# A change to a kernel

A Trainium2 kernel in Tile for eight cores. Each change is traced through the code before it is run; then its result is given, and at the end why.

## The inputs

From the reference program:

~~~python
kernel_name = 'mk_prb_d1_jaxref_r4_2d4126'
~~~

The reference program's inputs, by name, type and shape, before any split over the cores:

~~~text
L0_attn_x: bfloat16 [8, 512, 256]
L0_attn_W_q: bfloat16 [256, 256]
L0_attn_b_q: bfloat16 [256]
L0_attn_W_k: bfloat16 [256, 256]
L0_attn_b_k: bfloat16 [256]
L0_attn_W_v: bfloat16 [256, 256]
L0_attn_b_v: bfloat16 [256]
L0_attn_W_o: bfloat16 [256, 256]
L0_attn_b_o: bfloat16 [256]
L0_attn_rel_k_table: bfloat16 [5, 16]
L0_attn_rel_v_table: bfloat16 [5, 16]
L0_ffn_W_r: bfloat16 [256, 256]
L0_ffn_W_k: bfloat16 [256, 256]
L0_ffn_W_v: bfloat16 [256, 256]
L0_ffn_mu_r: bfloat16 [256]
L0_ffn_mu_k: bfloat16 [256]
~~~

## The kernel

This version passes the check below.

~~~python
import math
import ml_dtypes
import numpy as np
import concourse.replica_groups as rg
from concourse import bass, mybir
from concourse.libnrt import PhysicalAddress
ET = mybir.EngineType
AF = mybir.ActivationFunctionType
ALU = mybir.AluOpType
BF = mybir.dt.bfloat16
F32 = mybir.dt.float32
NCORES = 8
NJ = 4
LIMIT = 41472.0
ORDER = """
warm bn0 mab ag0 sq0 bn1 rc0 ag1 xn0 sq1 tbl tr0 rc1 xn1 eT0 tr1 bn2 mask KB1 bn3 K0 xb0 eT1 Q0 ag3 ag2 eK0 K1
rs2 qA0 QB1 Q1 eK1 qB0 D0 eQ1 D1 SC0 vb qA1 V0 xn3 E0 qB1 xb1 SC1 xn2 misc eV0 tr2 qf0 E1 SC2 emisc eT2 R QB2
pdA1 KB2 M0 E2 Q2 gR pdA0 SC3 eQ2 wtr M1 E3 SC4 abr0 K2 sQ1 dgA abr1 E4 rvd xb2 eK2 SC5 AV0 M3 abrs AV1 E5 wtk
pdB1 rr00 qA2 rr01 sk1 peA abk0 qB2 rr10 abk1 th0 rr11 pdB0 M5 abks pem SC6 sk0 th1 sQ0 SC7 ma0 E6 kk00 ma1
xb3 kk01 E7 dgB mm1 ek0 SC8 V2 peB E8 M7 SC9 eV2 gmm E9 SC10 M4 gr1 M8 kk10 mm0 E10 kk11 SC11 ek1 M9 wtv M6
E11 md0 ewv SC12 nr0 gtr kv1 nm0 E12 M2 ma2 SC13 eF1 AV4 AV3 E13 mm2 SC14 ma3 ot0 gr2 AV5 AV2 E14 md1 mm3 ifV
kv0 nr1 SC15 eO0 pz0 M12 SC16 nm1 E15 eF0 pj0 AV8 AV11 E16 AV7 M13 yo0 AV6 SC17 X0 ot1 AV9 E17 M16 AV10 eO1
md2 SC18 nr2 pz1 pj1 nm2 M17 E18 SC19 yo1 ot2 pz2 AV13 X1 eO2 E19 AV12 AV18 pj2 AV14 AV15 yo2 md30 AV17 X2
md31 nr30 AV19 nm30 AV16 nr31 nm31 ot30 pz3 eO30 ot31 eO31 pj30 pj31 yo3 X3
"""
NC_ = 128 + 8 + 2 + 2
def input_shard_spec():
    return {"L0_attn_x": (("core_a", "core_b", "hbm"), None, None)}
def _consts():
    c = np.zeros((128, NC_), np.float32)
    p = np.arange(128)
    c[p, p] = 1.0
    c[p, 128 + p // 16] = 1.0
    c[:, 136] = (p // 16) % 2 == 0
    c[:, 137] = (p // 16) % 2 == 1
    c[0, 138:140] = -1.0
    c[1, 138] = 1.0
    c[2, 139] = 1.0
    return c.astype(ml_dtypes.bfloat16)
def _addr(arm, rank):
    base = arm.logical - arm.logical % NCORES
    return PhysicalAddress.from_phys(rg.logical_to_physical_core_id(base + rank, trn_type="TRN2"))
def kernel(tc, ins, outs):
    nc = tc.nc
    x, out = ins["L0_attn_x"], outs[0]
    W = {k: ins["L0_attn_W_" + k] for k in "qkvo"}
    B = {k: ins["L0_attn_b_" + k] for k in "qkvo"}
    FW = {k: ins["L0_ffn_W_" + k] for k in "rkv"}
    mu = {k: ins["L0_ffn_mu_" + k] for k in "rk"}
    rk, rv = ins["L0_attn_rel_k_table"], ins["L0_attn_rel_v_table"]
    cdram = nc.inline_tensor(_consts(), name="kconsts")
    V, S, G, T = nc.vector, nc.scalar, nc.gpsimd, nc.tensor
    with (
        tc.sbuf_pool(name="sb", bufs=1) as sb,
        tc.psum_pool(name="pss", bufs=2) as pss,
        tc.psum_pool(name="pso", bufs=1) as pso,
        tc.psum_pool(name="psm", bufs=3) as psm,
        tc.manual_schedule(),
    ):
        def tl(shape, name, dt=BF):
            return sb.tile(shape, dt, name=name)
        def pm(shape, name, dt=F32):
            return psm.tile(shape, dt, name=name, tag="m")
        every = [tl([128, NCORES, 256], f"every{j}") for j in range(NJ)]
        Y = [tl([128, 256], f"y{j}") for j in range(NJ)]
        X = tl([128, 4, 256], "X")
        cst = tl([128, NC_], "cst")
        rows = tl([1, 2, 256], "rows")
        bvb, bob, rvb = tl([128, 256], "bvb"), tl([128, 256], "bob"), tl([128, 48], "rvb")
        rkrep = tl([5, 8, 16], "rkrep")
        w = {k: tl([128, 2, 256], "w" + k) for k in "qkvo"}
        fw = {k: tl([128, 2, 256], "fw" + k) for k in "rkv"}
        ident, b8, D = cst[:, 0:128], cst[:, 128:136], cst[0:5, 138:140]
        xv = x[0].rearrange("(j p) c -> p j c", p=128)
        def ld(e, t, src):
            e.dma_start(out=t, in_=src)
        def wsrc(a):
            return a[:, :].rearrange("(a p) d -> p a d", p=128)
        def row(e, i, src):
            ld(e, rows[:, i], src[:].unsqueeze(0))
        ones = tl([128, 512], "ones")
        bqk = tl([128, 2, 2, 128], "bqk")
        V.memset(bqk[:], 0.0)
        S.preload_act_table_set("sqrt_and_others")
        ld(nc.sync, X[:, 0], xv[:, 0])
        ld(nc.scalar, cst[:], cdram[:, :])
        ld(nc.sync, X[:, 1], xv[:, 1])
        ld(nc.sync, w["k"][:], wsrc(W["k"]))
        ld(nc.sync, w["q"][:], wsrc(W["q"]))
        ld(nc.sync, X[:, 2:4], xv[:, 2:4])
        ld(G, bqk[0:1, 1].rearrange("p a b -> p (a b)"), B["k"][:].unsqueeze(0))
        ld(G, bqk[0:1, 0].rearrange("p a b -> p (a b)"), B["q"][:].unsqueeze(0))
        ld(G, bqk[1:2, 1].rearrange("p a (h d) -> p (a h) d", d=16), rk[0:1, :].unsqueeze(1).to_broadcast([1, 16, 16]))
        ld(nc.sync, w["v"][:], wsrc(W["v"]))
        ld(nc.sync, bvb[:], B["v"][:].unsqueeze(0).to_broadcast([128, 256]))
        ld(nc.sync, rvb[:], rv[0:3, :].rearrange("r d -> (r d)").unsqueeze(0).to_broadcast([128, 48]))
        ld(nc.sync, bob[:], B["o"][:].unsqueeze(0).to_broadcast([128, 256]))
        ld(nc.sync, fw["r"][:], wsrc(FW["r"]))
        ld(nc.sync, fw["k"][:], wsrc(FW["k"]))
        row(nc.sync, 0, mu["r"])
        row(nc.sync, 1, mu["k"])
        ld(nc.sync, rkrep[:], rk[:, :].unsqueeze(1).to_broadcast([5, 8, 16]))
        ld(nc.sync, fw["v"][:], wsrc(FW["v"]))
        wov = W["o"][:, :].rearrange("(t g r) d -> t r g d", t=2, g=2)
        for t in range(2):
            ld(nc.sync, w["o"][64 * t : 64 * t + 64], wov[t])
        with tc.collective(
            replica_groups=[list(range(NCORES))], shared_outs=[e[:] for e in every], sems=NJ
        ) as cc:
            xnT = tl([128, 2, 514], "xnT")
            KT = tl([128, 2, 514], "KT")
            QAB = tl([128, 2, 2, 512], "QAB")
            VV = tl([128, 4, 2, 16, 17], "VV")
            maskA = tl([128, 2, 256], "maskA")
            eps = tl([128, 1], "eps", F32)
            vb = tl([128, 16, 16], "vb")
            nhalf = tl([128, 2], "nhalf", F32)
            okm = tl([128, 2, 128], "okm", mybir.dt.uint16)
            rvd = tl([128, 2, 17], "rvd")
            OT = tl([128, 4, 2, 128], "OT")
            warm = tl([128, 512], "warm")
            V.memset(warm[:], 0.0)
            V.memset(ones[:], 1.0)
            V.memset(eps[:], 1e-5)
            G.memset(nhalf[:], -0.5)
            G.memset(xnT[:, :, 0:2], 0.0)
            G.memset(KT[:, :, 0:2], 0.0)
            G.memset(VV[:, :, 1, :, 16:17], 1.0)
            G.memset(VV[0:1, 0, 0], 0.0)
            G.memset(rvd[:, :, 16:17], 0.0)
            G.memset(okm[:], 1)
            G.memset(OT[:], 0.0)
            def warmup(n):
                ps = pss.tile([128, 2, 512], F32, name="pswarm", tag="s")
                for i in range(n):
                    T.matmul(ps[:, i % 2], lhsT=warm[:, 0:128], rhs=warm[:], start=True, stop=True, skip_group_check=True)
            st = tl([128, 4, 6], "st", F32)
            mv = tl([128, 4, 2], "mv", F32)
            ve = tl([128, 4], "ve", F32)
            rstd = tl([128, 4], "rstd", F32)
            nmr = tl([128, 4], "nmr", F32)
            xn = tl([128, 4, 256], "xn")
            def stats(j):
                V.bn_stats(st[:, j], X[:, j])
                V.bn_aggr(mv[:, j], st[:, j])
            def rs(j0, n):
                s = slice(j0, j0 + n)
                G.tensor_scalar(ve[:, s], mv[:, s, 1], 1e-5, None, ALU.add)
                G.tensor_tensor(rstd[:, s], ve[:, s], nhalf[:, 0:n], ALU.pow)
            def rs_act(j):
                S.activation(ve[:, j : j + 1], mv[:, j, 1:2], AF.Sqrt, bias=eps[:])
            def xnorm(j):
                V.tensor_scalar(xn[:, j], X[:, j], mv[:, j, 0:1], rstd[:, j : j + 1], ALU.subtract, ALU.mult)
            def xnorm_act(j):
                G.tensor_scalar(nmr[:, j : j + 1], mv[:, j, 0:1], rstd[:, j : j + 1], -1.0, ALU.mult, ALU.mult)
                S.activation(xn[:, j], X[:, j], AF.Identity, bias=nmr[:, j : j + 1], scale=rstd[:, j : j + 1])
            psT_ = {}
            def tr(j0, n):
                ps = psT_[j0] = pm([128, 2, n * 128], "psT", BF)
                for j in range(j0, j0 + n):
                    for c in range(2):
                        T.transpose(
                            ps[:, c, 128 * (j - j0) : 128 * (j - j0) + 128], xn[:, j, 128 * c : 128 * c + 128], ident
                        )
            def eT(j0, n):
                V.tensor_copy(xnT[:, :, 2 + 128 * j0 : 2 + 128 * (j0 + n)], psT_[j0][:])
            mAB = tl([128, 2], "mAB", F32)
            def qk_bias(nm, j0, n):
                qk_tile(nm, j0, n)
                for t in range(2):
                    T.matmul(
                        ps_[nm, j0][:, t], lhsT=bqk[:, "qk".index(nm), t], rhs=ones[:, 0 : 128 * n],
                        start=(t == 0), stop=False, skip_group_check=True,
                    )
            def qk_mm(nm, j0, n):
                ps = ps_[nm, j0]
                for t in range(2):
                    for c in range(2):
                        T.matmul(
                            ps[:, t], lhsT=w[nm][:, c, 128 * t : 128 * t + 128],
                            rhs=xnT[:, c, 2 + 128 * j0 : 2 + 128 * (j0 + n)],
                            start=False, stop=(c == 1), skip_group_check=True,
                        )
            Qf = tl([128, 2, 512], "Qf")
            ps_ = {}
            def qk_tile(nm, j0, n):
                if j0 == 0:
                    if "qk0" not in ps_:
                        ps_["qk0"] = pss.tile([128, 2, 512], F32, name="psqk0", tag="s")
                    ps_[nm, j0] = ps_["qk0"][:, "kq".index(nm), 0:256].rearrange("p (a b) -> p a b", a=2)
                else:
                    ps_[nm, j0] = pm([128, 2, 128 * n], "ps" + nm)[:]
            def qk_pe(nm, j0, n):
                if j0 == 0:
                    qk_bias(nm, j0, n)
                qk_mm(nm, j0, n)
            def ev_k(j0, n):
                s = slice(2 + 128 * j0, 2 + 128 * (j0 + n))
                V.tensor_copy(KT[:, :, s], ps_["k", j0])
            def ev_q(j0, n):
                s = slice(128 * j0, 128 * (j0 + n))
                V.tensor_copy(Qf[:, :, s], ps_["q", j0])
            def q_a(j0, n):
                s = slice(128 * j0, 128 * (j0 + n))
                V.tensor_tensor(QAB[:, 0, :, s], Qf[:, :, s], maskA[:, :, 0 : 128 * n], ALU.mult)
            def q_b(j0, n):
                s = slice(128 * j0, 128 * (j0 + n))
                V.tensor_tensor(QAB[:, 1, :, s], Qf[:, :, s], QAB[:, 0, :, s], ALU.subtract)
            U = [(0, 0, 0), (0, 0, 1)]
            U += [(1, 1, 0), (1, 1, 1), (0, 1, 0), (0, 1, 1)]
            U += [(k, 2, t) for k in (2, 1, 0) for t in range(2)]
            U += [(k, 3, t) for t in range(2) for k in (3, 2, 0, 1)]
            PT = {u: tl([128, 8, 128], f"PT{u[0]}{u[1]}{u[2]}") for u in U}
            pst_ = {}
            def score(u):
                k, j, gp = u
                ps = pss.tile([128, 2, 2, 256], F32, name="pssc", tag="s")
                for t in range(2):
                    for b in range(2):
                        r = 64 * gp + 32 * b
                        T.matmul(
                            ps[:, b, t],
                            lhsT=KT[r : r + 32, t, 2 + 128 * k : 130 + 128 * k],
                            rhs=QAB[r : r + 32, :, t, 128 * j : 128 * j + 128],
                            start=True, stop=True, skip_group_check=True,
                        )
                pst_[u] = ps
            def expu(u):
                k, j, gp = u
                S.activation(
                    PT[u][:].rearrange("p h q -> p (h q)"), pst_[u][:].rearrange("p b t x -> p (b t x)"), AF.Exp, scale=0.25
                )
            def maskp(u):
                k, j, gp = u
                if k == j:
                    G.affine_select(
                        PT[u][:], PT[u][:], [[0, 8], [1, 128]], ALU.is_ge, 0.0, base=-2, channel_multiplier=-1
                    )
                elif k == j - 1:
                    a = PT[u][96:128, :, 0:1]
                    G.affine_select(a, a, [[0, 8], [0, 1]], ALU.is_ge, 0.0, base=30, channel_multiplier=-1)
            po = {}
            def av(u):
                k, j, gp = u
                first = j not in po
                if first:
                    po[j] = pso.tile([128, 272], F32, name="po", tag="o")
                for t in range(2):
                    for b in range(2):
                        for e in range(2):
                            h = 8 * gp + 4 * t + 2 * b + e
                            T.matmul(
                                po[j][:, 17 * h : 17 * h + 17], lhsT=PT[u][:, 4 * b + 2 * t + e],
                                rhs=VV[:, k, 1, h], start=(first and t + b + e == 0), stop=False,
                                skip_group_check=True,
                            )
            def av_md(j, gp=None):
                hs = slice(0, 16) if gp is None else slice(8 * gp, 8 * gp + 8)
                for m in range(2):
                    T.matmul(
                        po[j][:, 17 * hs.start : 17 * hs.stop], lhsT=ident,
                        rhs=md[:, j, m, hs].rearrange("p h d -> p (h d)"),
                        start=False, stop=(m == 1), skip_group_check=True,
                    )
            def hperm(a):
                return a.rearrange("p (t g r) -> p g t r", t=2, g=2)
            def vproj(jp):
                ps = ps_["v", jp] = pm([128, 2, 256], "psv")
                for jj in range(2):
                    j = 2 * jp + jj
                    for c in range(2):
                        T.matmul(
                            ps[:, jj], lhsT=xnT[:, c, 2 + 128 * j : 130 + 128 * j], rhs=hperm(w["v"][:, c]),
                            start=(c == 0), stop=(c == 1),
                        )
            def eV(jp):
                ps = ps_["v", jp]
                V.tensor_tensor(
                    VV[:, 2 * jp : 2 * jp + 2, 1, :, 0:16], ps[:].rearrange("p j (h d) -> p j h d", d=16),
                    vb[:].unsqueeze(1).to_broadcast([128, 2, 16, 16]), ALU.add,
                )
                j0 = 2 * jp
                nc.sync.dma_start(out=VV[1:128, j0 : j0 + 2, 0], in_=VV[0:127, j0 : j0 + 2, 1])
                lo = max(j0, 1)
                nc.sync.dma_start(out=VV[0:1, lo : j0 + 2, 0], in_=VV[127:128, lo - 1 : j0 + 1, 1])
            rd = tl([128, 6], "rd", F32)
            R = tl([128, 2, 8], "R")
            def misc_b():
                ps = ps_["misc"] = pm([128, 8], "psmisc")
                T.matmul(ps[:, 0:2], lhsT=rkrep[:].rearrange("r h d -> r (h d)"), rhs=D, start=True, stop=True)
                for wi in range(2):
                    for c in range(2):
                        T.matmul(
                            ps[:, 2 + 2 * wi + c : 3 + 2 * wi + c], lhsT=rows[:, wi, 128 * c : 128 * c + 128],
                            rhs=ones[0:1, 0:1], start=True, stop=True,
                        )
            def e_misc():
                V.tensor_copy(rd[:], ps_["misc"][:, 0:6])
            def mk_R():
                for m in range(2):
                    G.tensor_scalar(R[:, m], b8, rd[:, m : m + 1], None, ALU.mult)
            pd = tl([128, 2, 2, 512], "pd")
            pe = tl([128, 4, 2, 16], "pe")
            md = tl([128, 4, 2, 16, 17], "md")
            def pdm(hf, m):
                s = slice(256 * hf, 256 * hf + 256)
                V.tensor_tensor(
                    pd[:, m, :, s], Qf[:, :, s], KT[:, :, 1 + m + 256 * hf : 257 + m + 256 * hf], ALU.mult
                )
            def diag_j(ps, s, first=True):
                for t in range(2):
                    o = ps.rearrange("p m (g t r) -> p t m g r", g=2, t=2)[:, t]
                    T.matmul(
                        o, lhsT=Qf[:, t, s], rhs=R[:].rearrange("p m (g r) -> p m g r", g=2), start=(first and t == 0), stop=False,
                        skip_group_check=True,
                    )
                    for m in range(2):
                        T.matmul(o[:, m], lhsT=pd[:, m, t, s], rhs=b8, start=False, stop=True, skip_group_check=True)
            def diag_pe(hf):
                ps = ps_["pst", hf] = pm([128, 2, 2, 16], "pst")
                for jj in range(2):
                    j = 2 * hf + jj
                    diag_j(ps[:, jj], slice(128 * j, 128 * j + 128), jj == 0)
            def pexp(hf):
                S.activation(pe[:, 2 * hf : 2 * hf + 2], ps_["pst", hf][:], AF.Exp, scale=0.25)
            def md_add(j):
                V.tensor_tensor(md[:, j], VV[:, j], rvd[:].unsqueeze(2).to_broadcast([128, 2, 16, 17]), ALU.add)
            def md_mul(j):
                G.tensor_tensor(md[:, j], md[:, j], pe[:, j].unsqueeze(3).to_broadcast([128, 2, 16, 17]), ALU.mult)
            rl = tl([128, 4, 16], "rl", F32)
            On = tl([128, 4, 16, 16], "On")
            def pov(j):
                return po[j][:].rearrange("p (h d) -> p h d", d=17)
            def nrec(j, hs):
                V.reciprocal(rl[:, j, hs], pov(j)[:, hs, 16])
            def nmul(j, hs):
                V.tensor_tensor(
                    On[:, j, hs], pov(j)[:, hs, 0:16],
                    rl[:, j, hs].unsqueeze(2).to_broadcast([128, hs.stop - hs.start, 16]), ALU.mult,
                )
            def ot(j, cs):
                ps = ps_["ot", j, cs[0]] = pm([128, len(cs), 128], "pot", BF)
                for i, c in enumerate(cs):
                    T.transpose(ps[:, i], On[:, j, 8 * c : 8 * c + 8, :].rearrange("p h d -> p (h d)"), ident)
            def eO(j, cs):
                n = len(cs)
                V.copy_predicated(OT[:, j, cs[0] : cs[0] + n], okm[:, 0:n], ps_["ot", j, cs[0]][:])
            py = {}
            xb = tl([128, 4, 256], "xb")
            def xbias(j):
                G.tensor_tensor(xb[:, j], X[:, j], bob[:], ALU.add)
            def proj0(j):
                py[j] = pm([128, 256], "py")
                T.matmul(py[j][:], lhsT=ident, rhs=xb[:, j], start=True, stop=False)
            def proj(j, cs):
                for c in cs:
                    T.matmul(py[j][:], lhsT=OT[:, j, c], rhs=w["o"][:, c], start=False, stop=(c == 1))
            def yout(j):
                V.tensor_tensor(Y[j][:], py[j][:], F[:, j], ALU.add)
            ov = out[:, :, :].rearrange("b (j p) c -> j p b c", p=128)
            def exchange(j):
                for arm in tc.SwitchCoreId(engines=[ET.Pool, ET.SP], n=128):
                    rank = arm.logical % NCORES
                    root = _addr(arm, 0)
                    if rank != 0:
                        mask = rg.get_dma_mask_from_physical(arm.pa.phys, root.phys)
                        cc.remote_dma(
                            every[j][:, rank, :], Y[j][:], remote_sem=cc.sems[j],
                            pid=root.pnc, routing_id=root.rid, dma_engine_mask=mask,
                        )
                    else:
                        if j == 0:
                            cc.wait_entry_barrier(synchronizes=[])
                        n = 0
                        for r in range(1, NCORES):
                            src = _addr(arm, r)
                            n += bin(rg.get_dma_mask_from_physical(src.phys, arm.pa.phys)).count("1")
                        nc.sync.dma_start(out=ov[j][:, 0], in_=Y[j][:])
                        cc.wait_inc(cc.sems[j], n, acquire=[every[j][:]])
                        nc.sync.dma_start(out=ov[j][:, 1:8], in_=every[j][:, 1:8])
            AB = tl([128, 2, 2, 2, 256], "AB")
            wvT = tl([128, 2, 256], "wvT")
            th = tl([128, 4, 256], "th")
            ka = tl([128, 2, 512], "ka")
            kr = tl([128, 2, 512], "kr")
            F = tl([128, 4, 256], "F")
            def wtr(nm):
                ps = ps_["w", nm] = pm([128, 2, 256], "pswt", BF)
                for a in range(2):
                    for c in range(2):
                        T.transpose(ps[:, c, 128 * a : 128 * a + 128], fw[nm][:, a, 128 * c : 128 * c + 128], ident)
            def e_wv():
                V.tensor_scalar(wvT[:], ps_["w", "v"][:], 0.5, None, ALU.mult)
            def abm(nm, c):
                wi = "rk".index(nm)
                V.tensor_scalar(
                    AB[:, wi, 0, c], ps_["w", nm][:, c], rd[:, 2 + 2 * wi + c : 3 + 2 * wi + c], None, ALU.mult
                )
            def abs_(nm):
                wi = "rk".index(nm)
                V.tensor_tensor(AB[:, wi, 1], ps_["w", nm][:], AB[:, wi, 0], ALU.subtract)
            CP = [(0, 0), (1, 0), (0, 1), (1, 1)]
            def ffn_r(jp, jj):
                if jj == 0:
                    ps_["r", jp] = pm([128, 2, 256], "psr")
                ps = ps_["r", jp]
                if True:
                    j = 2 * jp + jj
                    for i, (c, pv) in enumerate(CP):
                        T.matmul(
                            ps[:, jj], lhsT=xnT[:, c, 2 - pv + 128 * j : 130 - pv + 128 * j], rhs=AB[:, 0, pv, c],
                            start=(i == 0), stop=(i == 3),
                        )
            def th_(jp):
                S.activation(th[:, 2 * jp : 2 * jp + 2], ps_["r", jp][:], AF.Tanh, scale=0.5)
            def ffn_k(dch, hf):
                if hf == 0:
                    ps_["kk", dch] = pm([128, 512], "psk")
                ps = ps_["kk", dch]
                for i, (c, pv) in enumerate(CP[2 * hf : 2 * hf + 2], 2 * hf):
                    T.matmul(
                        ps[:], lhsT=AB[:, 1, pv, c, 128 * dch : 128 * dch + 128], rhs=xnT[:, c, 2 - pv : 514 - pv],
                        start=(i == 0), stop=(i == 3),
                    )
            def e_k(dch):
                ps = ps_["kk", dch][:]
                V.tensor_scalar(kr[:, dch], ps, 0.0, None, ALU.max)
                V.tensor_tensor(ka[:, dch], kr[:, dch], kr[:, dch], ALU.mult)
            def ffn_v(jp):
                ps = ps_["kv", jp] = pm([128, 2, 256], "pskv")
                for jj in range(2):
                    j = 2 * jp + jj
                    for dch in range(2):
                        T.matmul(
                            ps[:, jj], lhsT=ka[:, dch, 128 * j : 128 * j + 128], rhs=wvT[:, dch],
                            start=(dch == 0), stop=(dch == 1),
                        )
            def eF(jp):
                V.scalar_tensor_tensor(
                    F[:, 2 * jp : 2 * jp + 2], th[:, 2 * jp : 2 * jp + 2], 1.0, ps_["kv", jp][:], ALU.add, ALU.mult
                )
            def vbias():
                for t in range(2):
                    G.tensor_tensor(
                        vb[:].rearrange("p (g t r) d -> p g t r d", g=2, t=2)[:, :, t],
                        bvb[:].rearrange("p (t g r d) -> p t g r d", t=2, g=2, d=16)[:, t],
                        rvb[:, 0:16].unsqueeze(1).unsqueeze(1).to_broadcast([128, 2, 4, 16]), ALU.add,
                    )
            def rvdiff():
                G.tensor_tensor(
                    rvd[:, :, 0:16], rvb[:, 16:48].rearrange("p (m d) -> p m d", m=2),
                    rvb[:, 0:16].unsqueeze(1).to_broadcast([128, 2, 16]), ALU.subtract,
                )
            def qf0():
                G.tensor_tensor(Qf[:, :, 0:128], QAB[:, 0, :, 0:128], QAB[:, 1, :, 0:128], ALU.add)
            sqk = tl([128, 2, 2, 512], "sqk")
            R2 = tl([128, 16], "R2")
            red = tl([128, 3], "red")
            m3 = tl([1, 3], "m3", F32)
            bound = tl([1, 1], "bound", F32)
            safe = tl([1, 1], "safe", mybir.dt.int32)
            def sq_k(t):
                G.tensor_tensor(sqk[:, 1, t], KT[:, t, 2:514], KT[:, t, 2:514], ALU.mult)
            def sq_q(t):
                V.tensor_tensor(sqk[:, 0, t], Qf[:, t], Qf[:, t], ALU.mult)
            def g_rel():
                r = R[:].rearrange("p m h -> p (m h)")
                V.tensor_tensor(R2[:], r, r, ALU.mult)
            def g_norms():
                ps = ps_["gn"] = pm([128, 3, 4, 16], "psgn")
                T.matmul(
                    ps[:, 2], lhsT=ones[:, 0:128], rhs=R2[:].unsqueeze(1).to_broadcast([128, 4, 16]),
                    start=True, stop=True, skip_group_check=True,
                )
                for i in range(2):
                    for t in range(2):
                        for j in range(4):
                            T.matmul(
                                ps[:, i, j, 8 * t : 8 * t + 8], lhsT=sqk[:, i, t, 128 * j : 128 * j + 128], rhs=b8,
                                start=False, stop=True, skip_group_check=True,
                            )
            def g_max():
                V.tensor_reduce(red[:], ps_["gn"][:].rearrange("p a j h -> p a (j h)"), mybir.AxisListType.X, ALU.max)
            scr_ = {}
            def g_tr():
                scr_["t"] = pm([128, 512], "psgt")
                ps = ps_["gt"] = scr_["t"][0:1, 0:384].rearrange("p (a k) -> p a k", a=3)
                for i in range(3):
                    T.matmul(
                        ps[:, i], lhsT=red[:, i : i + 1], rhs=ident, start=(i == 0), stop=True, skip_group_check=True
                    )
            def g_flag():
                V.tensor_reduce(m3[:], ps_["gt"], mybir.AxisListType.X, ALU.max)
                V.scalar_tensor_tensor(bound[:], m3[:, 1:2], m3[:, 2:3], m3[:, 0:1], ALU.add, ALU.mult)
                V.tensor_scalar(safe[:], bound[:], LIMIT, None, ALU.is_le)
            def slow_path():
                dsc, Z, ebase = tl([128, 2, 16], "dsc", F32), tl([128, 514], "Z", F32), tl([128, 514], "ebase", F32)
                mx, ls, P = tl([128, 1], "mx", F32), tl([128, 1], "ls", F32), tl([128, 512], "Pslow")
                PTs, dv, o1 = tl([128, 4, 128], "PTs"), tl([128, 2, 16], "dv", F32), tl([128, 16], "o1", F32)
                o2, b8f, qm = tl([128, 16, 16], "o2"), tl([128, 8], "b8f", F32), tl([128, 128], "qm")
                vj, nm = tl([128, 2, 16, 17], "vj"), tl([128, 896], "nmask", F32)
                scr = scr_["t"]
                G.memset(ebase[:], math.e)
                G.memset(nm[:], 0.0)
                G.affine_select(nm[:], nm[:], [[-1, 896]], ALU.is_ge, -1e30, base=382, channel_multiplier=1)
                G.tensor_copy(b8f[:], b8)
                with tc.For_i(0, 4, 1, hint_engines=(), name="slowj") as j:
                    s = bass.ds(j * 128, 128)
                    ps = scr[:, 0:32].rearrange("p (m h) -> p m h", m=2)
                    diag_j(ps, s)
                    V.tensor_copy(dsc[:], ps)
                    V.tensor_copy(vj[:], VV[:, bass.ds(j, 1)].rearrange("p j m h d -> p (j m) h d"))
                    with tc.If(j == 0):
                        V.memset(dsc[0:1, 0], -1e30)
                    V.tensor_tensor(
                        vj[:, :, :, 0:16], vj[:, :, :, 0:16],
                        rvd[:, :, 0:16].unsqueeze(2).to_broadcast([128, 2, 16, 16]), ALU.add,
                    )
                    with tc.For_i(0, 4, 1, hint_engines=(), name="slowh") as r2:
                        for g in range(2):
                            for t in range(2):
                                h0 = 8 * g + 4 * t
                                hd = bass.ds(r2 + h0, 1)
                                V.tensor_scalar(qm[:], Qf[:, t, s], b8f[:, bass.ds(r2 + 4 * g, 1)], None, ALU.mult)
                                T.matmul(scr[:], lhsT=qm[:], rhs=KT[:, t, 2:514], start=True, stop=True)
                                V.scalar_tensor_tensor(
                                    Z[:, 0:512], scr[:], 0.25, nm[:, bass.ds(384 - j * 128, 512)], ALU.mult, ALU.add
                                )
                                V.tensor_scalar(
                                    Z[:, 512:514], dsc[:, :, hd].rearrange("p m h -> p (m h)"), 0.25, None, ALU.mult
                                )
                                V.tensor_reduce(mx[:], Z[:], mybir.AxisListType.X, ALU.max)
                                V.tensor_scalar(Z[:], Z[:], mx[:], None, ALU.subtract)
                                G.tensor_tensor(Z[:], ebase[:], Z[:], ALU.pow)
                                V.tensor_reduce(ls[:], Z[:], mybir.AxisListType.X, ALU.add)
                                V.reciprocal(ls[:], ls[:])
                                V.tensor_scalar(Z[:], Z[:], ls[:], None, ALU.mult)
                                V.tensor_copy(P[:], Z[:, 0:512])
                                for k in range(4):
                                    ks = slice(128 * k, 128 * k + 128)
                                    T.matmul(
                                        scr[:, ks], lhsT=P[:, ks], rhs=ident, start=(k == 0), stop=True,
                                        skip_group_check=True,
                                    )
                                V.tensor_copy(PTs[:].rearrange("p k q -> p (k q)"), scr[:])
                                pa = scr[:, 0:16]
                                for k in range(4):
                                    T.matmul(
                                        pa, lhsT=PTs[:, k],
                                        rhs=VV[:, k, 1, hd, 0:16].rearrange("p h d -> p (h d)"), start=(k == 0), stop=(k == 3),
                                    )
                                V.tensor_copy(dv[:], vj[:, :, hd, 0:16].rearrange("p m h d -> p m (h d)"))
                                V.scalar_tensor_tensor(o1[:], dv[:, 0], Z[:, 512:513], pa, ALU.mult, ALU.add)
                                V.scalar_tensor_tensor(
                                    o2[:, hd].rearrange("p h d -> p (h d)"), dv[:, 1], Z[:, 513:514], o1[:], ALU.mult, ALU.add
                                )
                    for c in range(2):
                        T.matmul(
                            scr[:, 128 * c : 128 * c + 128], lhsT=o2[:, 8 * c : 8 * c + 8].rearrange("p h d -> p (h d)"),
                            rhs=ident, start=(c == 0), stop=True, skip_group_check=True,
                        )
                    V.tensor_copy(OT[:, bass.ds(j, 1)].rearrange("p j c q -> p (j c q)"), scr[:, 0:256])
                G.memset(okm[:], 0)
            def guard():
                r = nc.values_load(
                    safe[:], min_val=0, max_val=1, skip_runtime_bounds_check_because="a comparison writes it: 0 or 1",
                )
                with tc.If(r != 1, preferred_fallthrough_block=True, name="slow"):
                    slow_path()
            def dummy(n):
                ps = pm([128, 512], "psdum")
                for i in range(n):
                    T.matmul(ps[:], lhsT=warm[:, 0:128], rhs=warm[:], start=True, stop=True, skip_group_check=True)
            allh = slice(0, 16)
            hh = (slice(0, 8), slice(8, 16))
            def qmask0(e):
                def f():
                    S.activation(QAB[:, e, :, 0:128], ps_["q", 0], AF.Copy, scale=mAB[:, e : e + 1])
                return f
            ops = {
                "warm": lambda: warmup(7),
                "mab": lambda: V.tensor_copy(mAB[:], cst[:, 136:138]),
                "tbl": lambda: S.preload_act_table_set("exp_and_others"),
                "mask": lambda: G.tensor_scalar(
                    maskA[:], ones[:].rearrange("p (a b) -> p a b", a=2), mAB[:, 0:1], None, ALU.mult
                ),
                "rs2": lambda: rs(2, 2),
                "vb": vbias, "rvd": rvdiff, "misc": misc_b, "emisc": e_misc, "R": mk_R, "qf0": qf0,
                "dgA": lambda: diag_pe(0), "dgB": lambda: diag_pe(1), "peA": lambda: pexp(0), "peB": lambda: pexp(1),
                "pem": lambda: G.memset(pe[0:1, 0, 0], 0.0),
                "wtr": lambda: wtr("r"), "wtk": lambda: wtr("k"), "wtv": lambda: wtr("v"), "ewv": e_wv,
                "abrs": lambda: abs_("r"), "abks": lambda: abs_("k"),
                "qA0": qmask0(0), "qB0": qmask0(1),
                "qA1": lambda: q_a(1, 1), "qB1": lambda: q_b(1, 1), "qA2": lambda: q_a(2, 2), "qB2": lambda: q_b(2, 2),
            }
            def add(name, fn, *a):
                ops[name] = lambda: fn(*a)
            for j in range(4):
                add(f"bn{j}", V.bn_stats, st[:, j], X[:, j])
                add(f"ag{j}", V.bn_aggr, mv[:, j], st[:, j])
                add(f"xn{j}", xnorm, j)
                add(f"ma{j}", md_add, j)
                add(f"mm{j}", md_mul, j)
                add(f"pz{j}", proj0, j)
                add(f"xb{j}", xbias, j)
                add(f"yo{j}", yout, j)
                add(f"X{j}", exchange, j)
            for j in range(3):
                add(f"md{j}", av_md, j)
                add(f"nr{j}", nrec, j, allh)
                add(f"nm{j}", nmul, j, allh)
                add(f"ot{j}", ot, j, [0, 1])
                add(f"eO{j}", eO, j, [0, 1])
                add(f"pj{j}", proj, j, [0, 1])
            for g in range(2):
                add(f"md3{g}", av_md, 3, g)
                add(f"nr3{g}", nrec, 3, hh[g])
                add(f"nm3{g}", nmul, 3, hh[g])
                add(f"ot3{g}", ot, 3, [g])
                add(f"eO3{g}", eO, 3, [g])
                add(f"pj3{g}", proj, 3, [g])
                add(f"sq{g}", rs_act, g)
                add(f"rc{g}", V.reciprocal, rstd[:, g : g + 1], ve[:, g : g + 1])
                add(f"abr{g}", abm, "r", g)
                add(f"abk{g}", abm, "k", g)
                add(f"V{2 * g}", vproj, g)
                add(f"eV{2 * g}", eV, g)
                add(f"pdA{g}", pdm, 0, g)
                add(f"pdB{g}", pdm, 1, g)
                for h in range(2):
                    add(f"kk{g}{h}", ffn_k, g, h)
                    add(f"rr{g}{h}", ffn_r, g, h)
                add(f"ek{g}", e_k, g)
                add(f"th{g}", th_, g)
                add(f"kv{g}", ffn_v, g)
                add(f"eF{g}", eF, g)
            for i, (j, n) in enumerate([(0, 1), (1, 1), (2, 2)]):
                add(f"tr{i}", tr, j, n)
                add(f"eT{i}", eT, j, n)
                for c in "kq":
                    add(f"{c.upper()}{i}", qk_pe, c, j, n)
                if j:
                    for c in "kq":
                        add(f"{c.upper()}B{i}", qk_bias, c, j, n)
                add(f"eK{i}", ev_k, j, n)
                add(f"eQ{i}", ev_q, j, n)
            for i, u in enumerate(U):
                add(f"SC{i}", score, u)
                add(f"E{i}", expu, u)
                add(f"M{i}", maskp, u)
                add(f"AV{i}", av, u)
            for t in range(2):
                add(f"sk{t}", sq_k, t)
                add(f"sQ{t}", sq_q, t)
            ops.update(gR=g_rel, gmm=g_norms, gr1=g_max, gtr=g_tr, gr2=g_flag, ifV=guard)
            for i in range(10):
                add(f"D{i}", dummy, 1)
            for name in ORDER.split():
                ops[name]()
~~~

## The check

Each version is built for the chip and then run in the instruction-level simulator with its race detector on. The run must end, and the outputs must be finite and agree with the reference within bounds. A version can fail by a data race, a semaphore race, a deadlock, NaN or inf, wrong values, a read of memory that it has not written, or a refusal by the build. The simulator fills memory that was never written with NaN and refuses most reads of bytes that still belong to an earlier tile. Tile gives a tile its slot at its first write; tiles of one tag take their slots in the order in which the code first writes them, while other ready work may be reordered; a deadlock over slots is found when the kernel is built.

## Change 1, to the kernel above

~~~diff
--- before.py
+++ after.py
@@ -13,15 +13,15 @@
 NJ = 4
 LIMIT = 41472.0
 ORDER = """
-warm bn0 mab ag0 sq0 bn1 rc0 ag1 xn0 sq1 tbl tr0 rc1 xn1 eT0 tr1 bn2 mask KB1 bn3 K0 xb0 eT1 Q0 ag3 ag2 eK0 K1
-rs2 qA0 QB1 Q1 eK1 qB0 D0 eQ1 D1 SC0 vb qA1 V0 xn3 E0 qB1 xb1 SC1 xn2 misc eV0 tr2 qf0 E1 SC2 emisc eT2 R QB2
-pdA1 KB2 M0 E2 Q2 gR pdA0 SC3 eQ2 wtr M1 E3 SC4 abr0 K2 sQ1 dgA abr1 E4 rvd xb2 eK2 SC5 AV0 M3 abrs AV1 E5 wtk
-pdB1 rr00 qA2 rr01 sk1 peA abk0 qB2 rr10 abk1 th0 rr11 pdB0 M5 abks pem SC6 sk0 th1 sQ0 SC7 ma0 E6 kk00 ma1
-xb3 kk01 E7 dgB mm1 ek0 SC8 V2 peB E8 M7 SC9 eV2 gmm E9 SC10 M4 gr1 M8 kk10 mm0 E10 kk11 SC11 ek1 M9 wtv M6
-E11 md0 ewv SC12 nr0 gtr kv1 nm0 E12 M2 ma2 SC13 eF1 AV4 AV3 E13 mm2 SC14 ma3 ot0 gr2 AV5 AV2 E14 md1 mm3 ifV
-kv0 nr1 SC15 eO0 pz0 M12 SC16 nm1 E15 eF0 pj0 AV8 AV11 E16 AV7 M13 yo0 AV6 SC17 X0 ot1 AV9 E17 M16 AV10 eO1
-md2 SC18 nr2 pz1 pj1 nm2 M17 E18 SC19 yo1 ot2 pz2 AV13 X1 eO2 E19 AV12 AV18 pj2 AV14 AV15 yo2 md30 AV17 X2
-md31 nr30 AV19 nm30 AV16 nr31 nm31 ot30 pz3 eO30 ot31 eO31 pj30 pj31 yo3 X3
+warm bn0 mab ag0 sq0 bn1 rc0 ag1 xn0 sq1 tbl bcol rc1 tr0 xn1 eT0 tr1 bn2 mask K0 bn3 Q0 xb3 eT1 ag2 ebc eK0
+Q1 vb V0 ag3 qA0 eQ1 D0 rs2 qB0 eV0 K1 SC0 eK1 SC1 xb0 E0 qA1 misc xn3 qB1 rvd wtv qf0 emisc xn2 E1 SC2 R gR
+ewv tr2 M0 pdA1 E2 SC3 eT2 pdA0 Q2 M1 ma0 E3 xd SC4 dgA E4 M2 eQ2 K2 xmr1 SC5 peA M4 wtk qA2 pem E5 M3 AV0 AV1
+eK2 wtr qB2 V2 mm0 ewr ewk SC6 xmr0 SC7 sk1 E6 md0 xmk0 rr00 rr10 nr0 E7 rr11 pdB1 M5 M6 SC8 nm0 rr01 xmk1 th1
+AV4 AV2 eV2 M7 th0 SC9 AV5 E8 ma1 AV3 kk10 sQ1 sk0 kk11 sQ0 kk00 E9 ek1 SC10 kk01 M8 E10 gmm mm1 pdB0 SC11 ek0
+dgB M9 E11 SC12 xb1 md1 ma2 xb2 kv1 peB gr1 E12 ma3 SC13 mm2 eF1 kv0 E13 nr1 SC14 M12 eF0 gtr E14 ot0 nm1 SC15
+gr2 pz0 M13 AV8 mm3 E15 AV10 AV11 ifV AV9 AV6 ot1 AV7 md2 eO0 SC16 eO1 pj0 nr2 E16 SC17 nm2 pz1 yo0 pj1 AV13
+E17 X0 yo1 ot2 M16 SC18 eO2 pz2 AV15 E18 pj2 M17 SC19 X1 yo2 AV16 E19 AV14 X2 AV12 md30 md31 AV17 nr30 AV18
+nm30 AV19 nr31 nm31 ot30 pz3 eO30 ot31 eO31 pj30 pj31 yo3 X3
 """
 NC_ = 128 + 8 + 2 + 2
 def input_shard_spec():
@@ -79,8 +79,8 @@
         def row(e, i, src):
             ld(e, rows[:, i], src[:].unsqueeze(0))
         ones = tl([128, 512], "ones")
-        bqk = tl([128, 2, 2, 128], "bqk")
-        V.memset(bqk[:], 0.0)
+        bq = tl([128, 2, 128], "bq")
+        V.memset(bq[:], 0.0)
         S.preload_act_table_set("sqrt_and_others")
         ld(nc.sync, X[:, 0], xv[:, 0])
         ld(nc.scalar, cst[:], cdram[:, :])
@@ -88,9 +88,7 @@
         ld(nc.sync, w["k"][:], wsrc(W["k"]))
         ld(nc.sync, w["q"][:], wsrc(W["q"]))
         ld(nc.sync, X[:, 2:4], xv[:, 2:4])
-        ld(G, bqk[0:1, 1].rearrange("p a b -> p (a b)"), B["k"][:].unsqueeze(0))
-        ld(G, bqk[0:1, 0].rearrange("p a b -> p (a b)"), B["q"][:].unsqueeze(0))
-        ld(G, bqk[1:2, 1].rearrange("p a (h d) -> p (a h) d", d=16), rk[0:1, :].unsqueeze(1).to_broadcast([1, 16, 16]))
+        ld(G, bq[0:1].rearrange("p a b -> p (a b)"), B["q"][:].unsqueeze(0))
         ld(nc.sync, w["v"][:], wsrc(W["v"]))
         ld(nc.sync, bvb[:], B["v"][:].unsqueeze(0).to_broadcast([128, 256]))
         ld(nc.sync, rvb[:], rv[0:3, :].rearrange("r d -> (r d)").unsqueeze(0).to_broadcast([128, 48]))
@@ -165,22 +163,31 @@
             def eT(j0, n):
                 V.tensor_copy(xnT[:, :, 2 + 128 * j0 : 2 + 128 * (j0 + n)], psT_[j0][:])
             mAB = tl([128, 2], "mAB", F32)
-            def qk_bias(nm, j0, n):
+            def qk_mm(nm, j0, n):
+                biased = nm == "q" and j0 == 0
                 qk_tile(nm, j0, n)
-                for t in range(2):
-                    T.matmul(
-                        ps_[nm, j0][:, t], lhsT=bqk[:, "qk".index(nm), t], rhs=ones[:, 0 : 128 * n],
-                        start=(t == 0), stop=False, skip_group_check=True,
-                    )
-            def qk_mm(nm, j0, n):
                 ps = ps_[nm, j0]
                 for t in range(2):
+                    if biased:
+                        T.matmul(
+                            ps[:, t], lhsT=bq[:, t], rhs=ones[:, 0 : 128 * n], start=(t == 0), stop=False,
+                            skip_group_check=True,
+                        )
                     for c in range(2):
                         T.matmul(
                             ps[:, t], lhsT=w[nm][:, c, 128 * t : 128 * t + 128],
                             rhs=xnT[:, c, 2 + 128 * j0 : 2 + 128 * (j0 + n)],
-                            start=False, stop=(c == 1), skip_group_check=True,
-                        )
+                            start=(not biased and c == 0 and t == 0), stop=(c == 1), skip_group_check=True,
+                        )
+            bcol = tl([128, 2], "bcol", F32)
+            def bcol_pe():
+                ps = ps_["bcol"] = pm([128, 2], "psbc")
+                for t in range(2):
+                    T.matmul(
+                        ps[:, t : t + 1], lhsT=bq[:, t], rhs=ones[:, 0:1], start=(t == 0), stop=True, skip_group_check=True
+                    )
+            def e_bcol():
+                V.tensor_copy(bcol[:], ps_["bcol"][:])
             Qf = tl([128, 2, 512], "Qf")
             ps_ = {}
             def qk_tile(nm, j0, n):
@@ -191,15 +198,15 @@
                 else:
                     ps_[nm, j0] = pm([128, 2, 128 * n], "ps" + nm)[:]
             def qk_pe(nm, j0, n):
-                if j0 == 0:
-                    qk_bias(nm, j0, n)
                 qk_mm(nm, j0, n)
             def ev_k(j0, n):
                 s = slice(2 + 128 * j0, 2 + 128 * (j0 + n))
                 V.tensor_copy(KT[:, :, s], ps_["k", j0])
             def ev_q(j0, n):
                 s = slice(128 * j0, 128 * (j0 + n))
-                V.tensor_copy(Qf[:, :, s], ps_["q", j0])
+                V.tensor_tensor(
+                    Qf[:, :, s], ps_["q", j0], bcol[:].unsqueeze(2).to_broadcast([128, 2, 128 * n]), ALU.add
+                )
             def q_a(j0, n):
                 s = slice(128 * j0, 128 * (j0 + n))
                 V.tensor_tensor(QAB[:, 0, :, s], Qf[:, :, s], maskA[:, :, 0 : 128 * n], ALU.mult)
@@ -378,7 +385,9 @@
                         nc.sync.dma_start(out=ov[j][:, 0], in_=Y[j][:])
                         cc.wait_inc(cc.sems[j], n, acquire=[every[j][:]])
                         nc.sync.dma_start(out=ov[j][:, 1:8], in_=every[j][:, 1:8])
-            AB = tl([128, 2, 2, 2, 256], "AB")
+            wT = tl([128, 2, 2, 256], "wT")
+            xd = tl([128, 2, 512], "xd")
+            xm = tl([128, 2, 2, 512], "xm")
             wvT = tl([128, 2, 256], "wvT")
             th = tl([128, 4, 256], "th")
             ka = tl([128, 2, 512], "ka")
@@ -391,37 +400,30 @@
                         T.transpose(ps[:, c, 128 * a : 128 * a + 128], fw[nm][:, a, 128 * c : 128 * c + 128], ident)
             def e_wv():
                 V.tensor_scalar(wvT[:], ps_["w", "v"][:], 0.5, None, ALU.mult)
-            def abm(nm, c):
+            def e_w(nm):
+                V.tensor_copy(wT[:, "rk".index(nm)], ps_["w", nm][:])
+            def xdiff():
+                V.tensor_tensor(xd[:], xnT[:, :, 2:514], xnT[:, :, 1:513], ALU.subtract)
+            def xmix(nm, c):
                 wi = "rk".index(nm)
-                V.tensor_scalar(
-                    AB[:, wi, 0, c], ps_["w", nm][:, c], rd[:, 2 + 2 * wi + c : 3 + 2 * wi + c], None, ALU.mult
-                )
-            def abs_(nm):
-                wi = "rk".index(nm)
-                V.tensor_tensor(AB[:, wi, 1], ps_["w", nm][:], AB[:, wi, 0], ALU.subtract)
-            CP = [(0, 0), (1, 0), (0, 1), (1, 1)]
+                V.scalar_tensor_tensor(
+                    xm[:, wi, c], xd[:, c], rd[:, 2 + 2 * wi + c : 3 + 2 * wi + c], xnT[:, c, 1:513], ALU.mult, ALU.add
+                )
             def ffn_r(jp, jj):
                 if jj == 0:
                     ps_["r", jp] = pm([128, 2, 256], "psr")
-                ps = ps_["r", jp]
-                if True:
-                    j = 2 * jp + jj
-                    for i, (c, pv) in enumerate(CP):
-                        T.matmul(
-                            ps[:, jj], lhsT=xnT[:, c, 2 - pv + 128 * j : 130 - pv + 128 * j], rhs=AB[:, 0, pv, c],
-                            start=(i == 0), stop=(i == 3),
-                        )
+                s = slice(256 * jp + 128 * jj, 256 * jp + 128 * jj + 128)
+                for c in range(2):
+                    T.matmul(ps_["r", jp][:, jj], lhsT=xm[:, 0, c, s], rhs=wT[:, 0, c], start=(c == 0), stop=(c == 1))
             def th_(jp):
                 S.activation(th[:, 2 * jp : 2 * jp + 2], ps_["r", jp][:], AF.Tanh, scale=0.5)
-            def ffn_k(dch, hf):
-                if hf == 0:
+            def ffn_k(dch, c):
+                if c == 0:
                     ps_["kk", dch] = pm([128, 512], "psk")
-                ps = ps_["kk", dch]
-                for i, (c, pv) in enumerate(CP[2 * hf : 2 * hf + 2], 2 * hf):
-                    T.matmul(
-                        ps[:], lhsT=AB[:, 1, pv, c, 128 * dch : 128 * dch + 128], rhs=xnT[:, c, 2 - pv : 514 - pv],
-                        start=(i == 0), stop=(i == 3),
-                    )
+                T.matmul(
+                    ps_["kk", dch][:], lhsT=wT[:, 1, c, 128 * dch : 128 * dch + 128], rhs=xm[:, 1, c],
+                    start=(c == 0), stop=(c == 1),
+                )
             def e_k(dch):
                 ps = ps_["kk", dch][:]
                 V.tensor_scalar(kr[:, dch], ps, 0.0, None, ALU.max)
@@ -584,12 +586,12 @@
                 "mask": lambda: G.tensor_scalar(
                     maskA[:], ones[:].rearrange("p (a b) -> p a b", a=2), mAB[:, 0:1], None, ALU.mult
                 ),
-                "rs2": lambda: rs(2, 2),
+                "bcol": bcol_pe, "ebc": e_bcol, "rs2": lambda: rs(2, 2),
                 "vb": vbias, "rvd": rvdiff, "misc": misc_b, "emisc": e_misc, "R": mk_R, "qf0": qf0,
                 "dgA": lambda: diag_pe(0), "dgB": lambda: diag_pe(1), "peA": lambda: pexp(0), "peB": lambda: pexp(1),
                 "pem": lambda: G.memset(pe[0:1, 0, 0], 0.0),
                 "wtr": lambda: wtr("r"), "wtk": lambda: wtr("k"), "wtv": lambda: wtr("v"), "ewv": e_wv,
-                "abrs": lambda: abs_("r"), "abks": lambda: abs_("k"),
+                "ewr": lambda: e_w("r"), "ewk": lambda: e_w("k"), "xd": xdiff,
                 "qA0": qmask0(0), "qB0": qmask0(1),
                 "qA1": lambda: q_a(1, 1), "qB1": lambda: q_b(1, 1), "qA2": lambda: q_a(2, 2), "qB2": lambda: q_b(2, 2),
             }
@@ -621,8 +623,8 @@
                 add(f"pj3{g}", proj, 3, [g])
                 add(f"sq{g}", rs_act, g)
                 add(f"rc{g}", V.reciprocal, rstd[:, g : g + 1], ve[:, g : g + 1])
-                add(f"abr{g}", abm, "r", g)
-                add(f"abk{g}", abm, "k", g)
+                add(f"xmr{g}", xmix, "r", g)
+                add(f"xmk{g}", xmix, "k", g)
                 add(f"V{2 * g}", vproj, g)
                 add(f"eV{2 * g}", eV, g)
                 add(f"pdA{g}", pdm, 0, g)
@@ -639,9 +641,6 @@
                 add(f"eT{i}", eT, j, n)
                 for c in "kq":
                     add(f"{c.upper()}{i}", qk_pe, c, j, n)
-                if j:
-                    for c in "kq":
-                        add(f"{c.upper()}B{i}", qk_bias, c, j, n)
                 add(f"eK{i}", ev_k, j, n)
                 add(f"eQ{i}", ev_q, j, n)
             for i, u in enumerate(U):
~~~

### Trace

1. Hunks in order.
 - `ORDER`: new sequence. `KB*`, `QB*`, `abr*`, `abk*`, `abrs`, `abks` leave; `bcol`, `ebc`, `xd`, `xmr*`, `xmk*`, `ewr`, `ewk` enter. It moves every use of the PSUM tags `m` (3 slots), `s` (2), `o` (1).
 - `bqk` [128,2,2,128] becomes `bq` [128,2,128]. The loads of `B["k"]` and of `rk[0:1]` into it go.
 - `qk_bias` folds into `qk_mm`, only for q at j0=0; new `bcol` tile, `bcol_pe`, `e_bcol`.
 - `qk_pe` loses its bias call; `ev_q` adds `bcol`.
 - `AB` becomes `wT`, `xd`, `xm`; `abm`, `abs_` become `e_w`, `xdiff`, `xmix`; `ffn_r` and `ffn_k` use two matmuls per group.
 - The ops table follows. No semaphore code changes.

2. Is dropping the K bias and `rk[0]` wrong? Each score for query i loses q_i·(b_k + rk0), the same for every key. The diagonal terms use `D`, which forms rk1−rk0 and rk2−rk0, plus `pd = Qf*KT`, so they lose the same constant. Softmax over the row is unchanged, in `expu`, `pexp` and the slow path, which all read the same `KT`. `bound` is built from `sqk` of this same `KT`, so it still bounds the scores that are exponentiated. Closed by `c[0, 138:140] = -1.0`.

3. Is the q bias applied once? j0=0: the matmul with `bq[:, t]` over `ones` adds it; `qmask0` reads that PSUM, and `qf0` sums the two masked halves. `eQ0` is not in `ORDER`, so `bcol` is not added again. j0=1 and 2: no bias matmul, and `ev_q` adds `bcol`. `bcol` is `bq[:, t]`ᵀ·`ones[:,0:1]`, and only row 0 of `bq` is nonzero, giving b_q for partition p of half t. `V.memset(bq)` precedes the DMA of row 0, and `ones` is set before the ops. `ebc` stands before `eQ1`. `ev_q` has one PSUM input and one fp32 SBUF broadcast, and writes SBUF, which is legal for VectorE.

4. Start flags in `qk_mm`. Unbiased: start only at t=0, c=0. The Trainium skill's PSUM page says that `first_mm` clears the written bits of the whole bank over the quadrants and that a later matmul overwrites where the bit is clear. Sequence: t0c0 start, t0c1 adds, t1c0 finds clear bits and overwrites, t1c1 adds. For j0=2, [128,2,256] fp32 is 2048 B, exactly one bank; j0=1 is half. For j0=0, K lies in bank 0 and Q in bank 1 of the `psqk0` tile, so each start leaves the other alone. Biased: the t=0 bias starts, the t=1 bias overwrites on clear bits, the rest adds. `bcol_pe` does likewise.

5. Tag `m`, live tiles at each first write:
 - bcol; bcol+psT0; (`eT0`) bcol+psT1; (`eT1`, `ebc`) none.
 - Q1; Q1+V0; (`eQ1`) V0+dummy; (`eV0`) K1; (`eK1`) misc; misc+wtv; (`emisc`, `ewv`) tr2.
 - (`eT2`) Q2; Q2+dgA; (`eQ2`) dgA+K2; (`peA`) K2+wtk; (`eK2`) wtk+wtr; then V2: three. `ewr`, `ewk` leave V2; rr00; rr10: three. `th1`, `eV2`, `th0` leave none.
 - kk1; kk1+kk0; (`ek1`) kk0+gmm; (`ek0`) gmm+dgB; then kv1: three. `peB`, `gr1`, `eF1` empty it; kv0; `eF0`.
 - gtr; ot0; pz0: three, with gtr held until `ifV` because `slow_path` uses `scr_["t"]`. No allocation falls between pz0 and `ifV`, and `slow_path` takes no `pm` tile. Then ot1: ot0, py0, ot1, three. `eO0`, `eO1` leave py0; pz1: two. `yo0`, then `yo1`, before ot2; the tail has ot30, pz3, ot31 with `eO30` between.
 It never exceeds three.

6. Tag `s`: each SCn has E(n−2) written earlier. SC1 takes the slot of `psqk0` or `pswarm`, with `eK0`, `qA0`, `qB0` all earlier. SC2 follows E0 and E1; SC3 follows E2; a middle trip SC10 follows E9; SC17 follows E16; SC19 follows E18. Tag `o`: po1's first write AV4 comes after `nm0`; po2's AV8 after `nm1`; po3's AV13 after `nm2`. No cycle.

7. Does AV read unmasked or unwritten `PT`? M0, M1 precede AV0, AV1. AV4 follows M4, AV2 follows M2, AV5 follows M5, AV3 follows M3. AV8 and AV9 follow M8 and M9; AV6, AV7 follow M6, M7. AV13 follows M13, AV12 follows M12, AV16 and AV17 follow M16 and M17. For j=3, `md30` follows AV13, 15, 14, 12. `md31` sits before AV17, 18, 19, but addition commutes: AV16 has set its columns, and `nr31` comes after AV19. AV4 being first for j=1 clears the bank once; the other half then overwrites on clear bits.

8. Time mix: `xd` = x_t − x_{t−1} reads xnT 1..513, after `eT2`; columns 0:2 are zeroed by `G.memset(xnT[:, :, 0:2], 0.0)`. `xm` = xd·mu + x_{t−1}, equal to mu·x_t + (1−mu)·x_{t−1}, the former AB sum. The scalar `rd[:, 2+2*wi+c]` comes from `emisc`, earlier than `xmr1`. Both tensor inputs start at partition 0. The bf16 rounding of `xd` is one more ordinary rounding.

9. `ffn_r`: rr00 needs xmr0, xmr1, `ewr`, all earlier. rr01's start clears the bank's bits after rr00 has finished; the skill's PSUM page says data stays, and nothing adds to half 0 again. th1 follows rr10 and rr11, th0 follows rr00 and rr01. `ffn_k`: kk10 needs xmk0 and `ewk`; kk11 needs xmk1; kk00 and kk01 complete dch 0. `ek0` and `ek1` precede kv1, and `ewv` precedes it too.

10. Other reads: `ag2`, `ag3` precede `rs2`, which precedes xn3 and xn2. `vb` precedes `eV0`; `rvd` precedes `ma0`; `peA` and `pem` precede `mm0`; `peB` precedes `mm2`. `pdA1`, `pdA0` follow `qf0`, `eQ1`, `eK1`, and precede dgA. sk0, sk1, sQ0, sQ1 and gR precede `gmm`. `xb*` precede `pz*`. `eF1` and `eF0` precede `yo0`.

11. The guard: everything the slow block reads from outside it (`Qf`, `KT`, `R`, `pd`, `VV`, `rvd`, `cst`) is written before `ifV`, including `pdB0` and `eV2`. `eO0` still follows `ifV`, so `okm` gates every OT copy. py0 and po2 are open groups across it, but in banks other than `scr`. Exchanges keep their order X0 to X3 with `yo` ahead of each.

12. Forecast: no fault found. The riskiest new access is the third live `m` tile, py0, held across `ifV` beside gtr and ot0; it closes because `ot1` is issued after `ifV` releases gtr. The K bias removal closes by row invariance. SBUF growth is about 3.6 KB, small.

Verdict before the run: it passes the check (chance of passing: 91 in 100).

### Result

The version passed the check.

## Why change 1 passed

A near version read memory that it had not written, or went out of bounds:

~~~text
concourse.bass_interp.WorkerFailure: Worker process crashed during simulation: 1 (exit code 1), 2 (exit code 1), 3 (exit code 1), 4 (exit code 1), 5 (exit code 1), 6 (exit code 1), 7 (exit code 1), 8 (exit code 1)
Worker 1 raised RuntimeError: Attempt to read data for sbuf tensor R_209 (id: 71) accessed memory that's uninitialized
(The other workers' errors are in this exception's `raised`, and on stderr.)
~~~

From that version to this one:

~~~diff
--- before.py
+++ after.py
@@ -15,12 +15,12 @@
 ORDER = """
 warm bn0 mab ag0 sq0 bn1 rc0 ag1 xn0 sq1 tbl bcol rc1 tr0 xn1 eT0 tr1 bn2 mask K0 bn3 Q0 xb3 eT1 ag2 ebc eK0
-Q1 vb V0 ag3 qA0 eQ1 D0 rs2 qB0 eV0 K1 SC0 eK1 SC1 xb0 E0 qA1 misc xn3 qB1 rvd wtv qf0 emisc xn2 E1 gR SC2
-R ewv tr2 M0 pdA1 E2 SC3 eT2 pdA0 Q2 M1 ma0 E3 xd SC4 dgA E4 M2 eQ2 K2 xmr1 SC5 peA M4 wtk qA2 pem E5 M3 AV0
-AV1 eK2 wtr qB2 V2 mm0 ewr ewk SC6 xmr0 SC7 sk1 E6 md0 xmk0 rr00 rr10 nr0 E7 rr11 pdB1 M5 M6 SC8 nm0 rr01 xmk1
-th1 AV4 AV2 eV2 M7 th0 SC9 AV5 E8 ma1 AV3 kk10 sQ1 sk0 kk11 sQ0 kk00 E9 ek1 SC10 kk01 M8 E10 gmm mm1 pdB0 SC11
-ek0 dgB M9 E11 SC12 xb1 md1 ma2 xb2 kv1 peB gr1 E12 ma3 SC13 mm2 eF1 kv0 E13 nr1 SC14 M12 eF0 gtr E14 ot0 nm1
-SC15 gr2 pz0 M13 AV8 mm3 E15 AV10 AV11 ifV AV9 AV6 ot1 AV7 md2 eO0 SC16 eO1 pj0 nr2 E16 SC17 nm2 pz1 yo0 pj1
-AV13 E17 X0 yo1 ot2 M16 SC18 eO2 pz2 AV15 E18 pj2 M17 SC19 X1 yo2 AV16 E19 AV14 X2 AV12 md30 md31 AV17 nr30
-AV18 nm30 AV19 nr31 nm31 ot30 pz3 eO30 ot31 eO31 pj30 pj31 yo3 X3
+Q1 vb V0 ag3 qA0 eQ1 D0 rs2 qB0 eV0 K1 SC0 eK1 SC1 xb0 E0 qA1 misc xn3 qB1 rvd wtv qf0 emisc xn2 E1 SC2 R gR
+ewv tr2 M0 pdA1 E2 SC3 eT2 pdA0 Q2 M1 ma0 E3 xd SC4 dgA E4 M2 eQ2 K2 xmr1 SC5 peA M4 wtk qA2 pem E5 M3 AV0 AV1
+eK2 wtr qB2 V2 mm0 ewr ewk SC6 xmr0 SC7 sk1 E6 md0 xmk0 rr00 rr10 nr0 E7 rr11 pdB1 M5 M6 SC8 nm0 rr01 xmk1 th1
+AV4 AV2 eV2 M7 th0 SC9 AV5 E8 ma1 AV3 kk10 sQ1 sk0 kk11 sQ0 kk00 E9 ek1 SC10 kk01 M8 E10 gmm mm1 pdB0 SC11 ek0
+dgB M9 E11 SC12 xb1 md1 ma2 xb2 kv1 peB gr1 E12 ma3 SC13 mm2 eF1 kv0 E13 nr1 SC14 M12 eF0 gtr E14 ot0 nm1 SC15
+gr2 pz0 M13 AV8 mm3 E15 AV10 AV11 ifV AV9 AV6 ot1 AV7 md2 eO0 SC16 eO1 pj0 nr2 E16 SC17 nm2 pz1 yo0 pj1 AV13
+E17 X0 yo1 ot2 M16 SC18 eO2 pz2 AV15 E18 pj2 M17 SC19 X1 yo2 AV16 E19 AV14 X2 AV12 md30 md31 AV17 nr30 AV18
+nm30 AV19 nr31 nm31 ot30 pz3 eO30 ot31 eO31 pj30 pj31 yo3 X3
 """
 NC_ = 128 + 8 + 2 + 2
~~~

The easiest thing to break is the hand-written `ORDER`. By the code, `for name in ORDER.split(): ops[name]()` emits each op in that order, and an op that reads a tile before its writer is emitted has no earlier write to depend on.

The near version shows this. Its row ends `E1 gR SC2` and the next begins `R ewv`. `g_rel` then reads `R[:]` on VectorE before `mk_R` has filled it on Pool, and the simulator stops with `sbuf tensor R_209` and "uninitialized". The only change is that the passing version has `E1 SC2 R gR` (the rows after it are re-wrapped). The unchanged kernel also had `R` ahead of `gR`.

`R` in turn needs `rd`, which `emisc` fills, and `misc ... emisc ... SC2 R gR` keeps that order. `dgA` reads `R` later still.

The other tight place is tag `m` with three slots. Around the guard all three slots are held across `ifV`: that of `gtr` because `slow_path` uses `scr_["t"]`, that of `ot0` until `eO0`, and that of `pz0` until `yo0`. `ot1` comes after `ifV`, so it can take the slot of `gtr`, with no cycle. The pass shows that this order builds and that its simulator run ends; no run on a chip is shown.

The trace in hindsight. The forecast was right. Step 1's list of the names that leave `ORDER` omits `D1`, a dummy matmul whose result nothing reads. The slot recount in step 5 carries most weight: `m` peaks at three and `ot1` follows `ifV`, so no cycle. Step 7 holds for the late `md31`, since `AV16` comes before it and `nr31` after `AV19`.

The gap is in step 10: it places `gR` before `gmm`, and step 11 places the writing of `R` before `ifV`, but no step sets `R` against `gR`, the one pair that the near version got wrong. The printed `SC2 R gR` closes it. The pass settles, for the simulator, the slots and the masks before the `AV` reads. Nothing rested on left-out lines.

To carry over. When a hand-ordered op list is reshuffled, check for each op that the writer of every tile it reads comes earlier in the list, pair by pair, including neighbours such as `R` and `gR`.
